# A change to a kernel

A Trainium2 kernel in raw Bass. Each change is traced through the code before it is run; then its result is given, and at the end why.

## The inputs

From the reference program:

~~~python
kernel_name = 'mk_flamingo_gated_d4_seqx_r4_ca3a4e'
~~~

The reference program's inputs, by name, type and shape:

~~~text
x: float32 [2, 1024, 256]
ctx_512: float32 [2, 64, 128]
g_xattn: float32 [4]
g_ffn: float32 [4]
L0_xattn_Wq: float32 [256, 1024]
L0_xattn_Wk: float32 [128, 1024]
L0_xattn_Wv: float32 [128, 1024]
L0_xattn_Wo: float32 [1024, 256]
L0_xattn_bo: float32 [256]
L0_ffn_Wr: float32 [256, 8]
L0_ffn_W1: float32 [8, 256, 1024]
L0_ffn_W2: float32 [8, 1024, 256]
L1_xattn_Wq: float32 [256, 256]
L1_xattn_bq: float32 [256]
L1_xattn_Wk: float32 [128, 256]
L1_xattn_bk: float32 [256]
L1_xattn_Wv: float32 [128, 256]
L1_xattn_bv: float32 [256]
L1_ffn_base_W: float32 [256, 256]
L1_ffn_base_b: float32 [256]
L1_ffn_disc_mu: float32 [8, 256]
L1_ffn_disc_sigma: float32 [8, 256]
L1_ffn_down_W: float32 [8, 256, 64]
L1_ffn_down_b: float32 [8, 64]
L1_ffn_up_W: float32 [8, 64, 256]
L1_ffn_up_b: float32 [8, 256]
L1_ffn_conv_W: float32 [8, 256, 256]
L1_ffn_conv_b: float32 [8, 256]
L2_xattn_Wq: float32 [256, 256]
L2_xattn_Wkv: float32 [512, 128]
L2_xattn_Wo: float32 [256, 256]
L2_ffn_U1: float32 [256, 64]
L2_ffn_V1: float32 [64, 1024]
L2_ffn_b1: float32 [1024]
L2_ffn_U2: float32 [1024, 64]
L2_ffn_V2: float32 [64, 256]
L2_ffn_b2: float32 [256]
L3_xattn_ln1_g: float32 [256]
L3_xattn_ln1_b: float32 [256]
L3_xattn_ln2_g: float32 [256]
L3_xattn_ln2_b: float32 [256]
L3_xattn_a1_wq: float32 [16, 256, 32]
L3_xattn_a1_wk: float32 [16, 256, 32]
L3_xattn_a1_wv: float32 [16, 256, 32]
L3_xattn_a1_li1_w: float32 [512, 256]
L3_xattn_a1_li1_b: float32 [256]
L3_xattn_a1_lnx_g: float32 [256]
L3_xattn_a1_lnx_b: float32 [256]
L3_xattn_a1_lny_g: float32 [256]
L3_xattn_a1_lny_b: float32 [256]
L3_xattn_a1_ln3_g: float32 [256]
L3_xattn_a1_ln3_b: float32 [256]
L3_xattn_a1_li2_w: float32 [256, 1024]
L3_xattn_a1_li2_b: float32 [1024]
L3_xattn_a1_li3_w: float32 [1024, 256]
L3_xattn_a1_li3_b: float32 [256]
L3_xattn_a2_wq: float32 [16, 256, 32]
L3_xattn_a2_wk: float32 [16, 128, 32]
L3_xattn_a2_wv: float32 [16, 128, 32]
L3_xattn_a2_li1_w: float32 [512, 256]
L3_xattn_a2_li1_b: float32 [256]
L3_xattn_a2_lnx_g: float32 [256]
L3_xattn_a2_lnx_b: float32 [256]
L3_xattn_a2_lny_g: float32 [128]
L3_xattn_a2_lny_b: float32 [128]
L3_xattn_a2_ln3_g: float32 [256]
L3_xattn_a2_ln3_b: float32 [256]
L3_xattn_a2_li2_w: float32 [256, 1024]
L3_xattn_a2_li2_b: float32 [1024]
L3_xattn_a2_li3_w: float32 [1024, 256]
L3_xattn_a2_li3_b: float32 [256]
L3_ffn_ln_gamma: float32 [256]
L3_ffn_ln_beta: float32 [256]
L3_ffn_router_w: float32 [256, 8]
L3_ffn_gate_up_w: float32 [8, 256, 2048]
L3_ffn_down_w: float32 [8, 1024, 256]
L3_ffn_shared_gate_up_w: float32 [256, 512]
L3_ffn_shared_down_w: float32 [256, 256]
~~~

## The kernel

This version passes the check below. Parts that the changes do not touch are left out, as marked.

~~~python
from contextlib import ExitStack
import concourse.bass as bass
from concourse import mybir
F32 = mybir.dt.float32
I32 = mybir.dt.int32
BF16 = mybir.dt.bfloat16
ALU = mybir.AluOpType
ACT = mybir.ActivationFunctionType
AX_X = mybir.AxisListType.X
P = 128
D = 256
DC = D // P
B = 2
T = 2048
TILES = T // P
PAIRS = TILES // 2
# ... lines 17 to 20 left out
FC = FF // P
E = 8
PAIR = 2 * P
# ... lines 24 to 28 left out
def named_semaphores(nc, stage):
    taken = []
    def sem(name):
        taken.append(nc.alloc_semaphore(f"{stage}_{name}"))
        return taken[-1]
    def clear_semaphores():
        nc.clear_and_free_semaphores(taken)
        nc.all_engine_barrier()
    return sem, clear_semaphores
def make_core(nc, ctx):
    def sb(name, shape, dtype=F32):
        return ctx.enter_context(nc.sbuf_tensor(name, shape, dtype))
    return {
        "nc": nc,
        "x": sb("x_tokens", [P, TILES, D]),
        "xt": sb("x_features", [P, DC, T]),
        "xn": sb("xn_tokens", [P, TILES, D]),
# ... lines 46 to 51 left out
        "ps": ctx.enter_context(nc.psum_tensor("banks", [P, 8, 512], F32)),
    }
def plan_weights(core, area, name, make):
# ... lines 55 to 60 left out
        part = core["areas"][area][0:shape[0], used:used + size]
# ... lines 62 to 69 left out
    return loads, core["nc"].alloc_semaphore(f"{name}_weights_in"), 16 * len(loads), needed
def fetch(sp, plan):
    loads, weights_in, _, _ = plan
    for dst, src in loads:
        sp.dma_start(dst, src).then_inc(weights_in, 16)
def tiles_of(tensor):
    return lambda i: tensor[:, i, :]
def pair_of(tensor, j):
    return tensor[:, 2 * j:2 * j + 2, :].rearrange("p u d -> p (u d)")
# ... lines 79 to 94 left out
        last = eng.tensor_tensor(y, t, y, ALU.mult)
# ... lines 96 to 111 left out
def layer_norm(core, ctx, sem, name, on_vector=False, two_pairs=False):
    nc, ps = core["nc"], core["ps"]
    def sb(part, shape):
        return ctx.enter_context(nc.sbuf_tensor(f"{name}_{part}", shape, F32))
# ... lines 116 to 158 left out
    def turn(pe, j, src, bank=7):
# ... lines 160 to 167 left out
    def store(act, j, dsts, bank=7):
# ... lines 169 to 180 left out
def opening(core, a, ctx, sem):
    nc, ps = core["nc"], core["ps"]
    def sb(name, shape):
        return ctx.enter_context(nc.sbuf_tensor(f"open_{name}", shape, F32))
# ... lines 185 to 239 left out
            nc.vector.tensor_scalar(core["xn"][:, i, :], core["x"][:, i, :], mv[:, i, 0:1], rs[:, i:i + 1],
                                    ALU.subtract, ALU.mult).then_inc(x_normalised, 1)
# ... lines 242 to 260 left out
def stage_attention(core, a, name, width, scale, plan, following, source, out_tile, gate, bias,
                    norm_out, context, opens=False):
    nc, ps = core["nc"], core["ps"]
# ... lines 264 to 272 left out
    with ExitStack() as ctx:
        def sb(part, shape):
            return ctx.enter_context(nc.sbuf_tensor(f"{name}_{part}", shape, F32))
        _, weights_in, weights_total, (finish, bias_row, gb) = plan
        wq_t, wo, turns, wk, wv = finish(sb)
        sem, clear_semaphores = named_semaphores(nc, name)
# ... lines 279 to 282 left out
        bias_made, bias_added = sem("bias_made"), sem("bias_added")
        scores_ready, centred, exped = sem("scores_ready"), sem("centred"), sem("exped")
        probs_ready, probs_turned, probs_stored = sem("probs_ready"), sem("probs_turned"), sem("probs_stored")
        out_ready, out_added = sem("out_ready"), sem("out_added")
# ... lines 287 to 289 left out
        norm_measure, norm_root, norm_normalise, norm_turn, norm_store, norm_stored = layer_norm(core, ctx, sem, name + "_norm")
# ... lines 291 to 294 left out
        if narrow:
# ... lines 296 to 298 left out
            heads = sb("heads", [P, 2, chunks, P])
# ... lines 300 to 317 left out
        before = opening(core, a, ctx, sem) if opens else {}
        with nc.Block() as block:
            @block.sync
            def _(sp):
                if opens:
                    before["sync"](sp)
                    fetch(sp, plan)
                fetch(sp, following)
# ... lines 326 to 399 left out
                                last = nc.tensor.matmul(ps[:, 2 * (i % 2) + h, :], core["xt"][:, dc, i * P:(i + 1) * P],
                                                        fold_q[:, b, dc, h * 512:(h + 1) * 512],
                                                        start=(dc == 0), stop=(dc == DC - 1))
# ... lines 403 to 450 left out
                        norm_turn(pe, (i - TURN) // 2, tiles_of(core["xn"]))
# ... lines 452 to 488 left out
            def _(dve):
# ... lines 490 to 522 left out
                for i in range(TILES + OUT + 2):
# ... lines 524 to 544 left out
                        norm_normalise(dve, (i - OUT - 2) // 2, out_tile, tiles_of(core["xn"]))
                    if OUT <= i < TILES + OUT:
                        k = i - OUT
                        dve.wait_ge(out_ready, k + 1)
                        if bias:
                            dve.wait_ge(bias_added, k // 2 + 1)
                        out = ps[:, 6, 0:D]
                        if gate is None:
                            nc.vector.tensor_tensor(out_tile(k), out, out_tile(k), ALU.add).then_inc(out_added, 1)
                        else:
                            nc.vector.scalar_tensor_tensor(out_tile(k), out, gate, out_tile(k), ALU.mult,
                                                           ALU.add).then_inc(out_added, 1)
# ... lines 557 to 559 left out
        clear_semaphores()
def attention_weights(a, layout, bias, norm_out):
    def make(carve):
        loads, finish = layout(carve)
        bias_row, gb = carve([P, D]), carve([P, 2, DC])
# ... lines 565 to 589 left out
def experts_weights(a, router, affine=None, shared=None):
    def make(carve):
        wr, gb, s1, s2 = carve([P, DC, E]), None, None, None
        loads = [(wr[:, :, :], a[router].rearrange("(c p) e -> p c e", p=P))]
        if affine:
            gb = carve([P, 2, DC])
# ... lines 596 to 602 left out
def stage_experts(core, a, name, *, top, full, half, capacity, plan, following, w1, w2, swiglu, gate,
                  norm_behind=True):
    nc, ps = core["nc"], core["ps"]
# ... lines 606 to 611 left out
    with ExitStack() as ctx:
        def sb(part, shape, dtype=F32):
            return ctx.enter_context(nc.sbuf_tensor(f"{name}_{part}", shape, dtype))
        sem, clear_semaphores = named_semaphores(nc, name)
# ... lines 616 to 627 left out
        out_ready, y_stored = sem("out_ready"), sem("y_stored")
        gathered, added = [sem(f"gathered{q}") for q in range(4)], sem("added")
        if norm_behind:
            norm_measure, norm_root, norm_normalise, norm_turn, norm_store, norm_stored = layer_norm(core, ctx, sem, name + "_norm", on_vector=True, two_pairs=True)
# ... lines 632 to 661 left out
        w1_sb = sb("w1", [P, 2, DC, WIDE])
# ... lines 663 to 666 left out
        ht = sb("ht", [P, 2, FC, PAIR])
        yt = sb("yt", [P, 2, 2, D])
        yg = sb("yg", [P, 4, D])
        _, weights_in, weights_total, (wr, gb, s1, s2) = plan
# ... lines 671 to 703 left out
        with nc.Block() as block:
            @block.sync
            def _(sp):
# ... lines 707 to 720 left out
                def load(jj, p, before, size, after):
# ... lines 722 to 728 left out
                    if later(t - 1):
                        sp.wait_ge(out_ready, t - 2)
# ... lines 731 to 742 left out
                sp.wait_ge(out_ready, tiles - 2)
# ... lines 744 to 784 left out
            def _(pe):
                pe.wait_ge(weights_in, weights_total)
                for g in range(T // 512):
                    for dc in range(DC):
                        last = nc.tensor.matmul(ps[0:E, g, :], wr[:, dc, :], core["xt"][:, dc, g * 512:(g + 1) * 512],
                                                start=(dc == 0), stop=(dc == DC - 1))
# ... lines 791 to 852 left out
                def output(jj, p, size):
# ... lines 854 to 863 left out
                    last.then_inc(out_ready, 1)
# ... lines 865 to 876 left out
                        norm_turn(pe, j, tiles_of(core["xn"]))
            @block.scalar
            def _(act):
                act.wait_ge(weights_in, weights_total)
# ... lines 881 to 901 left out
                def activate(jj, p, size):
                    t = 2 * jj + p
                    for f in range(FC):
# ... lines 905 to 907 left out
                        else:
                            act.wait_ge(hid_ready, FC * t + (f + 1))
                            if f == 0 and later(t):
                                act.wait_ge(out_ready, t - 1)
                            nc.scalar.activation(ht[:, p, f, :], ps[:, f % 4, 0:PAIR], ACT.Relu).then_inc(hid_stored, 1)
                def store_y(jj, p, size):
                    t = 2 * jj + p
                    act.wait_ge(out_ready, t + 1)
# ... lines 916 to 932 left out
            def _(dve):
# ... lines 934 to 1081 left out
                if shared:
# ... lines 1083 to 1093 left out
                    for j in range(PAIRS + 1):
# ... lines 1095 to 1099 left out
                        if j >= 1:
                            q = j - 1
                            dve.wait_ge(s_out_ready, j)
                            x2 = core["x"][:, 2 * q:2 * q + 2, :].rearrange("p u d -> p (u d)")
                            stt(x2, ps[:, 3 + q % 2, :], gate, x2, ALU.mult, ALU.add).then_inc(s_added, 1)
                if swiglu:
# ... lines 1106 to 1108 left out
                    def multiply(t, p, f, size):
                        dve.wait_ge(silued, FC * t + (f + 1))
                        if f == 0 and later(t):
                            dve.wait_ge(out_ready, t - 1)
                        tt(ht[:, p, f, 0:size], sg[:, f % 4, 0:size], ps[:, f % 4, PAIR:PAIR + size], ALU.mult).then_inc(hid_stored, 1)
# ... lines 1114 to 1131 left out
        clear_semaphores()
# ... lines 1133 to 1142 left out
def stage_one_head(core, a, plan, following):
    nc, ps = core["nc"], core["ps"]
    gate = core["gate_attn"][:, 1:2]
    BK = B * KEYS
    with ExitStack() as ctx:
        _, weights_in, weights_total, (wq, wq_t, wk, wv, bq, bk, bv) = plan
        def sb(part, shape):
            return ctx.enter_context(nc.sbuf_tensor(f"l1a_{part}", shape, F32))
        sem, clear_semaphores = named_semaphores(nc, "l1a")
# ... lines 1152 to 1156 left out
        out_ready, out_added = sem("out_ready"), sem("out_added")
        norm_measure, norm_root, norm_normalise, norm_turn, norm_store, norm_stored = layer_norm(core, ctx, sem, "l1a_norm", on_vector=True, two_pairs=True)
# ... lines 1159 to 1167 left out
        with nc.Block() as block:
            @block.sync
            def _(sp):
                fetch(sp, following)
            @block.gpsimd
            def _(pool):
                nc.gpsimd.memset(ex[:, :, :, :, :], 0.0).then_inc(zeroed, 1)
            @block.tensor
            def _(pe):
                pe.wait_ge(weights_in, weights_total)
# ... lines 1178 to 1198 left out
                for j in range(PAIRS + 4):
# ... lines 1200 to 1221 left out
                        norm_turn(pe, j - 4, tiles_of(core["xn"]))
                    if 2 <= j <= PAIRS + 1:
                        k = j - 2
                        pe.wait_ge(probs_stored, k + 1)
                        if k >= 2:
                            pe.wait_ge(out_added, k - 1)
# ... lines 1228 to 1230 left out
                        last.then_inc(out_ready, 1)
            @block.scalar
            def _(act):
                act.wait_ge(w_ready, 1)
                copy_bank(nc, wq_t[:, :, :].rearrange("p c d -> p (c d)"), ps[:, 0, :]).then_inc(w_stored, 1)
                act.wait_ge(kv_ready, 1)
                for ec in range(DC):
                    last = nc.scalar.activation(keys_t[:, ec, :], ps[:, 1, ec * BK:(ec + 1) * BK], ACT.Identity,
                                                bias=bk[:, ec:ec + 1])
                last.then_inc(kv_stored, 1)
                act.wait_ge(fold_ready, 1)
                copy_bank(nc, fold_q[:, :, :].rearrange("p c k -> p (c k)"), ps[:, 3, 0:DC * BK]).then_inc(fold_stored, 1)
                copy_bank(nc, score_bias[:, :], ps[:, 4, 0:BK]).then_inc(fold_stored, 1)
                for j in range(PAIRS + 4):
                    if j < PAIRS:
                        act.wait_ge(centred, j + 1)
                        nc.scalar.activation(own(j), own(j), ACT.Exp).then_inc(exped, 1)
                    if 1 <= j <= PAIRS:
                        k = j - 1
                        act.wait_ge(probs_turned, k + 1)
                        if k >= 2:
                            act.wait_ge(out_ready, k - 1)
                        copy_bank(nc, pt[:, k % 2, :], ps[:, 4, 0:PAIR]).then_inc(probs_stored, 1)
                    if j >= 4:
                        norm_store(act, j - 4, [(core["xt"], None, None)])
            @block.vector
            def _(dve):
                dve.wait_ge(weights_in, weights_total)
# ... lines 1259 to 1263 left out
                for j in range(PAIRS + 4):
# ... lines 1265 to 1286 left out
                    if 2 <= j <= PAIRS + 1:
                        k = j - 2
                        dve.wait_ge(out_ready, k + 1)
                        x2 = pair_of(core["x"], k)
                        nc.vector.scalar_tensor_tensor(x2, ps[:, 5 + k % 2, :], gate, x2, ALU.mult,
                                                       ALU.add).then_inc(out_added, 1)
# ... lines 1293 to 1295 left out
        clear_semaphores()
# ... lines 1297 to 1309 left out
def stage_adapter(core, a, plan, following):
    nc, ps = core["nc"], core["ps"]
    gate = core["gate_ffn"][:, 1:2]
    R = 64
    with ExitStack() as ctx:
        _, weights_in, weights_total, (base, base_row, mu, sigma, down_b, up_b, conv_b) = plan
        def sb(part, shape, dtype=F32):
            return ctx.enter_context(nc.sbuf_tensor(f"l1f_{part}", shape, dtype))
        sem, clear_semaphores = named_semaphores(nc, "l1f")
# ... lines 1319 to 1323 left out
        const_made, bias_added = sem("const_made"), sem("bias_added")
        hid_ready, hid_stored, out_ready, out_added = sem("hid_ready"), sem("hid_stored"), sem("out_ready"), sem("out_added")
        norm_measure, norm_root, norm_normalise, norm_turn, norm_store, norm_stored = layer_norm(core, ctx, sem, "l1f_norm", on_vector=True, two_pairs=True)
# ... lines 1327 to 1345 left out
        ht = sb("ht", [P, 2, PAIR])
# ... lines 1347 to 1377 left out
        with nc.Block() as block:
            @block.sync
            def _(sp):
                fetch(sp, following)
            @block.gpsimd
            def _(pool):
# ... lines 1384 to 1402 left out
                for j in range(PAIRS):
# ... lines 1404 to 1406 left out
                    last.then_inc(bias_added, 1)
            @block.tensor
            def _(pe):
# ... lines 1410 to 1438 left out
                for j in range(PAIRS + 3):
# ... lines 1440 to 1448 left out
                    if 1 <= j <= PAIRS:
                        k = j - 1
                        pe.wait_ge(hid_stored, k + 1)
                        if k >= 2:
                            pe.wait_ge(out_added, k - 1)
# ... lines 1454 to 1457 left out
                                nc.tensor.matmul(out, core["xt"][:, dc, i * P:(i + 1) * P], base_t[:, dc, :],
                                                 start=(dc == 0), stop=False)
                            last = nc.tensor.matmul(out, ht[:, k % 2, u * P:(u + 1) * P], fold[:, k // (PAIRS // B), :],
                                                    start=False, stop=True)
                        last.then_inc(out_ready, 1)
                    if j >= 3:
                        norm_turn(pe, j - 3, tiles_of(core["xn"]))
            @block.scalar
            def _(act):
# ... lines 1467 to 1471 left out
                nc.scalar.activation(junk[:, 0:1], core["xt"][:, 0, 0:1], ACT.Copy).then_inc(squares_made, 1)
# ... lines 1473 to 1485 left out
                for j in range(PAIRS + 3):
                    if j < PAIRS:
                        act.wait_ge(hid_ready, j + 1)
                        if j >= 2:
                            act.wait_ge(out_ready, j - 1)
# ... lines 1491 to 1495 left out
            def _(dve):
                tt, ts = nc.vector.tensor_tensor, nc.vector.tensor_scalar
                dve.wait_ge(weights_in, weights_total)
# ... lines 1499 to 1542 left out
                for j in range(PAIRS + 3):
                    if 2 <= j <= PAIRS + 1:
                        k = j - 2
                        dve.wait_ge(out_ready, k + 1)
                        dve.wait_ge(bias_added, k + 1)
                        x2 = pair_of(core["x"], k)
                        nc.vector.scalar_tensor_tensor(x2, ps[:, 4 + k % 2, :], gate, x2, ALU.mult,
                                                       ALU.add).then_inc(out_added, 1)
# ... lines 1551 to 1553 left out
        clear_semaphores()
# ... lines 1555 to 1568 left out
def low_rank_weights(a):
    R = 64
    def make(carve):
        u1, v1 = carve([P, DC, P]), carve([P, FF])
        u2, v2 = carve([P, FC, P]), carve([P, D])
        b1, b2 = carve([P, FC]), carve([P, D])
# ... lines 1575 to 1579 left out
def stage_low_rank(core, a, plan, following):
    nc, ps = core["nc"], core["ps"]
    gate = core["gate_ffn"][:, 2:3]
    R = 64
    with ExitStack() as ctx:
        _, weights_in, weights_total, (u1, v1, u2, v2, b1, b2) = plan
        def sb(part, shape):
            return ctx.enter_context(nc.sbuf_tensor(f"l2f_{part}", shape, F32))
        sem, clear_semaphores = named_semaphores(nc, "l2f")
        zeroed, bias_made, bias_added = sem("zeroed"), sem("bias_made"), sem("bias_added")
        p_ready, p_stored, hid_ready, hid_stored = sem("p_ready"), sem("p_stored"), sem("hid_ready"), sem("hid_stored")
        q_ready, q_stored, out_ready, out_added = sem("q_ready"), sem("q_stored"), sem("out_ready"), sem("out_added")
        norm_measure, norm_root, norm_normalise, norm_turn, norm_store, norm_stored = layer_norm(core, ctx, sem, "l2f_norm", on_vector=True)
        pr = sb("pr", [P, 2, PAIR])
        ht = sb("ht", [P, 2, FC, PAIR])
        qr = sb("qr", [P, 2, PAIR])
        with nc.Block() as block:
            @block.sync
            def _(sp):
                fetch(sp, following)
            @block.gpsimd
            def _(pool):
                for n, padding in enumerate((u1[:, :, R:P], v1[R:P, :], u2[:, :, R:P], v2[R:P, :])):
                    if n >= 1:
                        pool.wait_ge(zeroed, n)
                    nc.gpsimd.memset(padding, 0.0).then_inc(zeroed, 1)
                pool.wait_ge(zeroed, 4)
                pool.wait_ge(bias_made, 1)
                for j in range(PAIRS):
                    for u in range(2):
                        i = 2 * j + u
                        last = nc.gpsimd.tensor_tensor(core["x"][:, i, :], core["x"][:, i, :], b2[:, :], ALU.add)
                    last.then_inc(bias_added, 1)
            @block.tensor
            def _(pe):
                pe.wait_ge(weights_in, weights_total)
# ... lines 1616 to 1620 left out
                        last = nc.tensor.matmul(ps[:, 6 + j % 2, 0:PAIR], u1[:, dc, :], core["xt"][:, dc, PAIR * j:PAIR * (j + 1)],
                                                start=(dc == 0), stop=(dc == DC - 1))
# ... lines 1623 to 1631 left out
                def output(k):
                    pe.wait_ge(q_stored, k + 1)
                    if k >= 1:
                        pe.wait_ge(out_added, k)
# ... lines 1636 to 1638 left out
                    last.then_inc(out_ready, 1)
# ... lines 1640 to 1656 left out
            def _(act):
                act.wait_ge(weights_in, weights_total)
# ... lines 1659 to 1664 left out
                for j in range(PAIRS + 1):
                    if j + 1 < PAIRS:
                        store_p(j + 1)
                    if j < PAIRS:
                        for f in range(FC):
# ... lines 1670 to 1673 left out
                            nc.scalar.activation(ht[:, j % 2, f, :], ps[:, n % 4, 0:PAIR], ACT.Gelu_apprx_tanh,
                                                 bias=b1[:, f:f + 1]).then_inc(hid_stored, 1)
                    if 1 <= j <= PAIRS:
                        k = j - 1
                        act.wait_ge(q_ready, k + 1)
                        if k >= 2:
                            act.wait_ge(out_ready, k - 1)
                        copy_bank(nc, qr[:, k % 2, :], ps[:, 4, 0:PAIR]).then_inc(q_stored, 1)
            @block.vector
            def _(dve):
                dve.wait_ge(weights_in, weights_total)
                nc.vector.tensor_scalar(b2[:, :], b2[:, :], gate, None, ALU.mult).then_inc(bias_made, 1)
                for j in range(PAIRS):
                    dve.wait_ge(out_ready, j + 1)
                    dve.wait_ge(bias_added, j + 1)
                    x2 = pair_of(core["x"], j)
                    nc.vector.scalar_tensor_tensor(x2, ps[:, 5, :], gate, x2, ALU.mult, ALU.add).then_inc(out_added, 1)
                    dve.drain()
                    norm_measure(dve, j, tiles_of(core["x"]))
                    norm_normalise(dve, j, tiles_of(core["x"]), tiles_of(core["xn"]))
        clear_semaphores()
L3_HEADS, L3_WIDTH = 16, 32
GROUP = P // L3_WIDTH
GROUPS = L3_HEADS // GROUP
# ... lines 1698 to 1701 left out
        return nc.dram_tensor(name, shape, dtype, kind="Internal").ap()
# ... lines 1703 to 1706 left out
def self_project_weights(a):
    HD = L3_HEADS * L3_WIDTH
    def make(carve):
        wq, wk, wv = carve([P, DC, HD]), carve([P, DC, HD]), carve([P, DC, HD])
        ln1 = carve([P, 2, D])
        gb = carve([P, 4, DC])
# ... lines 1713 to 1722 left out
def place_entries(nc, ctx):
# ... lines 1724 to 1726 left out
    return [nc.alloc_semaphore("l3_loaded0"), nc.alloc_semaphore("l3_loaded1")], stack, values
def load_entry(sp, scratch, entry, n, p):
    q_k_parts, v_scratch, _ = scratch
# ... lines 1730 to 1736 left out
    sp.dma_start(values[:, p], v_scratch[bass.ds(n, 1)].rearrange("a p c n -> p (a c) n")).then_inc(loaded[p], 16)
def stage_self_project(core, a, x1, scratch, entry, plan):
    nc, ps = core["nc"], core["ps"]
    q_k_parts, v_scratch, out_scratch = scratch
    HD = L3_HEADS * L3_WIDTH
    BANKS = HD // PAIR
    with ExitStack() as ctx:
        _, weights_in, weights_total, (wq, wk, wv, ln1, gb) = plan
        def sb(part, shape, dtype=F32):
            return ctx.enter_context(nc.sbuf_tensor(f"l3p_{part}", shape, dtype))
        sem, clear_semaphores = named_semaphores(nc, "l3p")
# ... lines 1748 to 1751 left out
        norm1_measure, norm1_root, norm1_normalise, norm1_turn, norm1_store, norm1_stored = layer_norm(core, ctx, sem, "l3p_norm1", on_vector=True)
        norm2_measure, norm2_root, norm2_normalise, norm2_turn, norm2_store, norm2_stored = layer_norm(core, ctx, sem, "l3p_norm2", on_vector=True)
# ... lines 1754 to 1759 left out
        with nc.Block() as block:
            @block.sync
            def _(sp):
                total = [0, 0]
                for k in range(PAIRS):
                    b, p, at = k // (PAIRS // B), k % 2, (k % (PAIRS // B)) * PAIR
# ... lines 1766 to 1793 left out
            def _(pool):
                for k in range(PAIRS):
                    for m in range(2 * BANKS):
                        pool.wait_ge(mid_made, 2 * BANKS * k + m + 1)
                        nc.gpsimd.tensor_tensor(parts[k % 2][2][:, m, :], rest[:, m, :], parts[k % 2][1][:, m, :],
                                                ALU.subtract).then_inc(low_made, 1)
            @block.tensor
            def _(pe):
                pe.wait_ge(weights_in, weights_total)
                for j in range(PAIRS + 1):
                    if j < PAIRS:
                        norm2_turn(pe, j, tiles_of(core["xn"]))
                    if j >= 1:
                        k = j - 1
                        pe.wait_ge(norm2_stored, k + 1)
                        for m in range(2 * BANKS):
                            w, src = (wq, core["xt"]) if m < BANKS else (wk, yt)
# ... lines 1811 to 1828 left out
            def _(act):
                act.wait_ge(weights_in, weights_total)
# ... lines 1831 to 1840 left out
                for j in range(PAIRS + 1):
                    if j < PAIRS:
                        norm2_store(act, j, [(core["xt"], gb[:, 0, :], gb[:, 1, :]), (yt, gb[:, 2, :], gb[:, 3, :])])
# ... lines 1844 to 1854 left out
            def _(dve):
                def remainder(k, m):
                    n = 2 * BANKS * k + m
                    dve.wait_ge(high_made, n + 1)
                    if k >= 1:
                        dve.wait_ge(low_made, n - 2 * BANKS + 1)
                    nc.vector.scalar_tensor_tensor(rest[:, m, :], ps[:, m, :], L3_WIDTH ** -0.5 if m < BANKS else 1.0,
                                                   parts[k % 2][0][:, m, :], ALU.mult, ALU.subtract).then_inc(rest_made, 1)
                dve.wait_ge(weights_in, weights_total)
                def both_norms(j):
                    norm1_measure(dve, j, tiles_of(core["xn"]))
                    norm1_normalise(dve, j, tiles_of(core["xn"]), tiles_of(x1))
                    affine_rows(nc, dve, x1[:, 2 * j:2 * j + 2, :], ln1)
                    norm2_measure(dve, j, tiles_of(x1))
                    norm2_normalise(dve, j, tiles_of(x1), tiles_of(core["xn"]))
                both_norms(0)
                both_norms(1)
                for k in range(PAIRS):
                    if k + 2 < PAIRS:
                        both_norms(k + 2)
                    for m in range(2 * BANKS):
                        remainder(k, m)
        clear_semaphores()
def affine_rows(nc, dve, pair, gb):
    for k, op in enumerate((ALU.mult, ALU.add)):
        dve.drain()
        nc.vector.tensor_tensor(pair, pair, gb[:, k, :].unsqueeze(1).to_broadcast([P, 2, D]), op)
    dve.drain()
def stage_self_attention(core, scratch, entry, following):
    nc, ps = core["nc"], core["ps"]
    q_k_parts, v_scratch, out_scratch = scratch
# ... lines 1886 to 1905 left out
    with ExitStack() as ctx:
        def sb(part, shape, dtype=F32):
            return ctx.enter_context(nc.sbuf_tensor(f"l3s_{part}", shape, dtype))
# ... lines 1909 to 1912 left out
        ex = ([core["xn"][:, 4 * n:4 * n + 4, :].rearrange("p a d -> p (a d)") for n in range(4)]
              + [core["xt"][:, n // 2, TOK * (n % 2):TOK * (n % 2 + 1)] for n in range(4)])
        fetch(nc.sync, following)
        with nc.Fori(0, ENTRIES // BODY) as jj:
            sem, clear_semaphores = named_semaphores(nc, "l3s")
            scores_ready, measured, exped, inverted = sem("scores_ready"), sem("measured"), sem("exped"), sem("inverted")
            masked, turned, stored = sem("masked"), sem("turned"), [sem("stored0"), sem("stored1")]
            out_ready, out_stored = sem("out_ready"), sem("out_stored")
            out_sent = [sem(f"out_sent{e}") for e in range(BODY)]
            with nc.Block() as block:
                @block.sync
                def _(sp):
                    load_entry(sp, scratch, entry, BODY * jj + 1, 1)
                    for e in range(BODY):
                        sp.wait_ge(out_ready, KC * (e + 1))
                        if e < BODY - 1:
                            load_entry(sp, scratch, entry, BODY * jj + e + 2, e % 2)
                        sp.wait_ge(out_stored, KC * (e + 1))
                        sp.dma_start(out_scratch[bass.ds(BODY * jj + e, 1)].rearrange("a p n -> p (a n)"),
                                     heads_out[:, e % 2, :]).then_inc(out_sent[e], 16)
                    for e in range(BODY):
                        sp.wait_ge(out_sent[e], 16)
                @block.gpsimd
                def _(pool):
                    for v in range(BODY * UNITS):
                        si = tile_of(v)
                        pool.wait_ge(inverted, v + 1)
                        nc.gpsimd.tensor_tensor(ex[v % RING][:, si * P:], ex[v % RING][:, si * P:],
                                                sm[:, v % RING:v % RING + 1].to_broadcast([P, TOK - si * P]), ALU.mult)
                        pool.drain()
                        nc.gpsimd.affine_select(out=ex[v % RING][:, si * P:(si + 1) * P], in_=ex[v % RING][:, si * P:(si + 1) * P],
                                                compare_op=ALU.is_gt, fill=0.0, base=0, pattern=[[1, P]],
                                                channel_multiplier=-1).then_inc(masked, 1)
                @block.tensor
                def _(pe):
# ... lines 1948 to 1974 left out
                    def output(w, q):
# ... lines 1976 to 1989 left out
                        if chunks and chunks[-1] == ends_at(si):
                            last.then_inc(out_ready, 1)
# ... lines 1992 to 2001 left out
                def store_turned(eng, op, v, side):
# ... lines 2003 to 2005 left out
                    for g, (u, c0, size) in enumerate(groups):
# ... lines 2007 to 2010 left out
                        if w >= 2:
                            eng.wait_ge(out_ready, w - 1)
# ... lines 2013 to 2020 left out
                def _(act):
                    for v in range(BODY * UNITS + OUT):
                        if v >= STORE:
                            store_turned(act, nc.scalar, v - STORE, 0)
                        if v < BODY * UNITS:
                            act.wait_ge(measured, v + 1)
                            if v >= RING:
                                act.wait_ge(turned, BANKFULS * ((v - RING) // UNITS) + groups_through((v - RING) % UNITS))
                            nc.scalar.activation(ex[v % RING][:, :], ps[:, 2 * (v % 2):2 * (v % 2) + 2, :].rearrange("p a n -> p (a n)"),
                                                 ACT.Exp, bias=mx[:, v % RING:v % RING + 1],
                                                 accum_out=sm[:, v % RING:v % RING + 1]).then_inc(exped, 1)
                        if v >= OUT and (v - OUT) % R == R - 1:
                            w = (v - OUT) // R
                            act.wait_ge(out_ready, w + 1)
                            si = ORDER[w % KC]
                            if w % KC == 0 and w // KC >= 2:
                                act.wait_ge(out_sent[w // KC - 2], 16)
                            copy_bank(nc, heads_out[:, w // KC % 2, si * P:(si + 1) * P],
                                      ps[:, 6 + w % 2, 0:P]).then_inc(out_stored, 1)
                @block.vector
                def _(dve):
                    for v in range(BODY * UNITS + OUT):
                        if v < BODY * UNITS:
                            dve.wait_ge(scores_ready, v + 1)
                            nc.vector.tensor_reduce(mx[:, v % RING:v % RING + 1],
                                                    ps[:, 2 * (v % 2):2 * (v % 2) + 2, :].rearrange("p a n -> p (a n)"),
                                                    AX_X, ALU.max, negate=True).then_inc(measured, 1)
                        if v >= STORE:
                            store_turned(dve, nc.vector, v - STORE, 1)
                        if 1 <= v <= BODY * UNITS:
                            dve.wait_ge(exped, v)
                            nc.vector.reciprocal(sm[:, (v - 1) % RING:(v - 1) % RING + 1],
                                                 sm[:, (v - 1) % RING:(v - 1) % RING + 1]).then_inc(inverted, 1)
            clear_semaphores()
        nc.sync.wait_ge(loaded[0], 16 * LOADS * (ENTRIES // 2 + 1))
        nc.all_engine_barrier()
def self_out_weights(a):
    def make(carve):
        w = carve([P, GROUPS, D])
        bias_row = carve([P, D])
        gb = carve([P, 2, DC])
        loads = [(w[:, :, :], a["L3_xattn_a1_li1_w"].rearrange("(g p) n -> p g n", p=P)),
                 (bias_row[:, :], rows(a["L3_xattn_a1_li1_b"])),
# ... lines 2064 to 2133 stand in the diff
        w3, b3 = carve([P, FC, D]), carve([P, D])
        gb, ln2 = carve([P, 2, DC]), None
        loads = [(w2[:, :, :], a[pfx + "li2_w"].rearrange("(c p) n -> p c n", p=P)), (b2[:, :], columns(a[pfx + "li2_b"])),
                 (w3[:, :, :], a[pfx + "li3_w"].rearrange("(c p) n -> p c n", p=P)), (b3[:, :], rows(a[pfx + "li3_b"]))]
        if second:
            loads += [(gb[:, k, :], columns(a["L3_ffn_" + n])) for k, n in enumerate(("ln_gamma", "ln_beta"))]
        else:
            ln2 = carve([P, 2, D])
            loads += [(gb[:, k, :], columns(a["L3_xattn_a2_lnx_" + n])) for k, n in enumerate("gb")]
# ... lines 2143 to 2152 stand in the diff
            return ctx.enter_context(nc.sbuf_tensor(f"{name}_{part}", shape, F32))
# ... lines 2154 to 2159 stand in the diff
        def x1_tile(i):
            return x1[:, i, :]
        whole, middle = (tiles_of(core["x"]), tiles_of(core["xn"])) if second else (x1_tile, x1_tile)
# ... lines 2163 to 2173 stand in the diff
                    pool.drain()
                    for u in range(2):
                        i = 2 * j + u
                        last = nc.gpsimd.tensor_tensor(xo[:, i, :], xo[:, i, :], b3[:, :], ALU.add)
# ... lines 2178 to 2186 stand in the diff
                                pe.wait_ge(hid_stored, n - 3)
                            for dc in range(DC):
                                last = nc.tensor.matmul(ps[:, n % 4, 0:PAIR], w2[:, dc, f * P:(f + 1) * P],
                                                        core["xt"][:, dc, PAIR * j:PAIR * (j + 1)],
                                                        start=(dc == 0), stop=(dc == DC - 1))
                            last.then_inc(hid_ready, 1)
                    if j >= 3:
                        norm2_turn(pe, j - 3, tiles_of(core["xn"]))
# ... lines 2195 to 2209 stand in the diff
                        for f in range(FC):
                            n = FC * j + f
                            act.wait_ge(hid_ready, n + 1)
                            if f == 0 and j >= 2:
                                act.wait_ge(out_ready, j - 1)
                            nc.scalar.activation(ht[:, j % 2, f, :], ps[:, n % 4, 0:PAIR], ACT.Gelu,
# ... lines 2216 to 2235 stand in the diff
                    if second:
                        dve.drain()
                    else:
                        affine_rows(nc, dve, x1[:, 2 * j:2 * j + 2, :], ln2)
                    norm2_measure(dve, j, middle)
                    norm2_normalise(dve, j, middle, tiles_of(core["xn"]))
        clear_semaphores()
def layout_l3(a):
    def layout(carve):
        HD = L3_HEADS * L3_WIDTH
        wq, wk, wv, wo = carve([P, DC, HD]), carve([P, HD]), carve([P, HD]), carve([P, HD // P, D])
        by_head = [(wk[:, :], a["L3_xattn_a2_wk"]), (wv[:, :], a["L3_xattn_a2_wv"])]
        by_head += [(wq[:, c, :], a["L3_xattn_a2_wq"][:, c * P:(c + 1) * P, :]) for c in range(DC)]
        loads = [(dst.rearrange("p (h d) -> p h d", h=L3_HEADS), src.rearrange("h p d -> p h d")) for dst, src in by_head]
        loads += [(wo[:, :, :], a["L3_xattn_a2_li1_w"].rearrange("(c p) n -> p c n", p=P))]
        def finish(sb):
            wq_t = sb("wq_t", [P, HD // P, D])
            turns = [([wq[:, dc, c * P:(c + 1) * P] for c in (2 * q, 2 * q + 1) for dc in range(DC)],
                      wq_t[:, 2 * q:2 * q + 2, :].rearrange("p c d -> p (c d)")) for q in range(2)]
            return wq_t, wo, turns, wk, wv
        return loads, finish
    return layout
def layer_3(core, a, plans):
    nc = core["nc"]
    scratch = self_attention_scratch(nc)
    with ExitStack() as ctx:
        x1 = ctx.enter_context(nc.sbuf_tensor("l3_x1", [P, TILES, D], F32))
        with ExitStack() as entries_ctx:
            entry = place_entries(nc, entries_ctx)
# ... lines 2265 to 2272 stand in the diff
    stage_experts(core, a, "l3f", top=2, full=TOP2_FULL, half=TOP2_HALF, capacity=None, plan=plans["l3f"], following=None,
                  w1="L3_ffn_gate_up_w", w2="L3_ffn_down_w", swiglu=True, gate=core["gate_ffn"][:, 3:4],
                  norm_behind=False)
def build_program(nc, a, out):
    a = dict(a, out=out)
    with ExitStack() as ctx:
        ctx.enter_context(nc.allow_non_contiguous_dma(reason="vectors of up to 1024 values, one per partition"))
        core = make_core(nc, ctx)
        makes = {
            "l0f": experts_weights(a, "L0_ffn_Wr"),
            "l1a": one_head_weights(a),
            "l1f": adapter_weights(a),
            "l2a": attention_weights(a, layout_l2(a), None, None),
            "l2f": low_rank_weights(a),
            "l3p": self_project_weights(a),
            "l3o": self_out_weights(a),
            "l3m1": mlp_weights(a, "L3_xattn_a1_", False),
            "l3a": attention_weights(a, layout_l3(a), "L3_xattn_a2_li1_b", ("L3_xattn_a2_ln3_g", "L3_xattn_a2_ln3_b")),
# ... lines 2291 to 2294 left out
        plans = {name: plan_weights(core, n % 2, name, make) for n, (name, make) in enumerate(makes.items())}
        with ExitStack() as first_ctx:
            def carve(shape):
                return first_ctx.enter_context(nc.sbuf_tensor(f"l0a_weights{nc.next_id()}", shape, F32))
            loads, needed = attention_weights(a, layout_l0(a), "L0_xattn_bo", None)(carve)
            plan = (loads, nc.alloc_semaphore("l0a_weights_in"), 16 * len(loads), needed)
            stage_attention(core, a, "l0a", 64, 64 ** -0.5, plan, plans["l0f"], tiles_of(core["x"]), tiles_of(core["x"]),
                            core["gate_attn"][:, 0:1], True, None, core["ctx_t"], opens=True)
        stage_experts(core, a, "l0f", top=1, full=E, half=0, capacity=T // E, plan=plans["l0f"], following=plans["l1a"],
                      w1="L0_ffn_W1", w2="L0_ffn_W2", swiglu=False, gate=core["gate_ffn"][:, 0:1])
        stage_one_head(core, a, plans["l1a"], plans["l1f"])
        stage_adapter(core, a, plans["l1f"], plans["l2a"])
        stage_attention(core, a, "l2a", 16, 16 ** -0.5, plans["l2a"], plans["l2f"], tiles_of(core["x"]), tiles_of(core["x"]),
                        core["gate_attn"][:, 2:3], None, None, core["ctx_t"])
        stage_low_rank(core, a, plans["l2f"], plans["l3p"])
        layer_3(core, a, plans)
# ... lines 2311 to 2324 left out
def kernel(**inputs):
# ... lines 2326 to 2331 left out
    for name in _INS:
        array = _np.ascontiguousarray(inputs[name])
        arrays[f"in_{name}_dram"] = array
        args[name] = nc.dram_tensor(f"in_{name}_dram", array.shape, _mybir.dt.from_np(array.dtype),
# ... lines 2336 to 2340 left out
~~~

## The check

Each version is built for the chip and then run in the instruction-level simulator with its race detector on. The run must end, and the outputs must be finite and agree with the reference within bounds. A version can fail by a data race, a semaphore race, a deadlock, NaN or inf, wrong values, a read of memory that it has not written, or a refusal by the build. The simulator fills memory that was never written with NaN and refuses most reads of bytes that still belong to an earlier tile. The race detector takes semaphore waits and drains, with what follows from them, as order. Queue order serves between TensorE's matmuls and transposes, except in the row-tile case below; on another engine it does not order a compute instruction's write after an earlier compute instruction's read, whatever the distance. It also counts as data races, when nothing orders them, two engines on one PSUM bank and 32-partition quadrant, reads included; two matmuls from different row tiles of one tiling mode into one bank and quadrant; and two Pool instructions in which different Q7 cores both read or both write the same 16 partitions, the cores being counted from each operand's start partition. A wait on an engine's compute instruction covers its earlier compute instructions. Most reads of SBUF or PSUM bytes last written under another tensor's name are refused, padding included.

## Change 1, to the kernel above

~~~diff
--- before.py
+++ after.py
@@ -2064,70 +2064,6 @@
                  (gb[:, 0, :], columns(a["L3_xattn_a1_ln3_g"])), (gb[:, 1, :], columns(a["L3_xattn_a1_ln3_b"]))]
         return loads, (w, bias_row, gb)
     return make
-def stage_self_out(core, a, x1, xo, scratch, plan, following):
-    nc, ps = core["nc"], core["ps"]
-    q_k_parts, v_scratch, out_scratch = scratch
-    G = GROUPS
-    with ExitStack() as ctx:
-        _, weights_in, weights_total, (w, bias_row, gb) = plan
-        def sb(part, shape):
-            return ctx.enter_context(nc.sbuf_tensor(f"l3o_{part}", shape, F32))
-        sem, clear_semaphores = named_semaphores(nc, "l3o")
-        bias_added, out_ready, out_added = sem("bias_added"), sem("out_ready"), sem("out_added")
-        heads_in = [sem(f"heads_in{j}") for j in range(PAIRS)]
-        norm_measure, norm_root, norm_normalise, norm_turn, norm_store, norm_stored = layer_norm(core, ctx, sem, "l3o_norm", on_vector=True)
-        heads = sb("heads", [P, 4, G, PAIR])
-        def xo_tile(i):
-            return xo[:, i, :]
-        with nc.Block() as block:
-            @block.sync
-            def _(sp):
-                for j in range(PAIRS):
-                    b, at = j // (PAIRS // B), (j % (PAIRS // B)) * PAIR
-                    if j >= 4:
-                        sp.wait_ge(out_ready, j - 3)
-                    sp.dma_start(heads[:, j % 4], out_scratch[b * G:(b + 1) * G, :, at:at + PAIR].rearrange("g p n -> p g n")
-                                 ).then_inc(heads_in[j], 16)
-                    if j == 3:
-                        fetch(sp, following)
-            @block.gpsimd
-            def _(pool):
-                pool.wait_ge(weights_in, weights_total)
-                for j in range(PAIRS):
-                    for u in range(2):
-                        last = nc.gpsimd.tensor_tensor(xo_tile(2 * j + u), x1[:, 2 * j + u, :], bias_row[:, :], ALU.add)
-                    last.then_inc(bias_added, 1)
-            @block.tensor
-            def _(pe):
-                pe.wait_ge(weights_in, weights_total)
-                for j in range(PAIRS + 2):
-                    if j < PAIRS:
-                        pe.wait_ge(heads_in[j], 16)
-                        if j >= 2:
-                            pe.wait_ge(out_added, j - 1)
-                        for u in range(2):
-                            for g in range(G):
-                                last = nc.tensor.matmul(ps[:, j % 2, u * D:(u + 1) * D], heads[:, j % 4, g, u * P:(u + 1) * P],
-                                                        w[:, g, :], start=(g == 0), stop=(g == G - 1))
-                        last.then_inc(out_ready, 1)
-                    if j >= 2:
-                        norm_turn(pe, j - 2, tiles_of(core["xn"]))
-            @block.scalar
-            def _(act):
-                act.wait_ge(weights_in, weights_total)
-                for j in range(PAIRS):
-                    norm_store(act, j, [(core["xt"], gb[:, 0, :], gb[:, 1, :])])
-            @block.vector
-            def _(dve):
-                for j in range(PAIRS):
-                    dve.wait_ge(out_ready, j + 1)
-                    dve.wait_ge(bias_added, j + 1)
-                    x2 = pair_of(xo, j)
-                    nc.vector.tensor_tensor(x2, ps[:, j % 2, :], x2, ALU.add).then_inc(out_added, 1)
-                    dve.drain()
-                    norm_measure(dve, j, xo_tile)
-                    norm_normalise(dve, j, xo_tile, tiles_of(core["xn"]))
-        clear_semaphores()
 def mlp_weights(a, pfx, second):
     def make(carve):
         w2, b2 = carve([P, DC, FF]), carve([P, FC])
@@ -2143,10 +2079,11 @@
             loads += [(ln2[:, k, :], rows(a["L3_xattn_ln2_" + n])) for k, n in enumerate("gb")]
         return loads, (w2, b2, w3, b3, gb, ln2)
     return make
-def stage_mlp(core, x1, xo, second, plan, following):
+def stage_mlp(core, x1, xo, second, plan, following, front=None, heads_scratch=None):
     nc, ps = core["nc"], core["ps"]
     name = "l3m2" if second else "l3m1"
     gate = core["gate_attn"][:, 3:4]
+    ring = 1 if front else 2
     with ExitStack() as ctx:
         _, weights_in, weights_total, (w2, b2, w3, b3, gb, ln2) = plan
         def sb(part, shape):
@@ -2154,6 +2091,12 @@
         sem, clear_semaphores = named_semaphores(nc, name)
         summed, hid_ready, hid_stored = sem("summed"), sem("hid_ready"), sem("hid_stored")
         out_ready, out_added = sem("out_ready"), sem("out_added")
+        if front:
+            _, front_in, front_total, (w1, b1, front_gb) = front
+            bias_added, front_ready, front_added = sem("bias_added"), sem("front_ready"), sem("front_added")
+            heads_in = [sem(f"heads_in{j}") for j in range(PAIRS)]
+            norm0_measure, norm0_root, norm0_normalise, norm0_turn, norm0_store, norm0_stored = layer_norm(core, ctx, sem, name + "_norm0", on_vector=True)
+            heads = sb("heads", [P, 4, GROUPS, PAIR])
         norm1_measure, norm1_root, norm1_normalise, norm1_turn, norm1_store, norm1_stored = layer_norm(core, ctx, sem, name + "_norm1", on_vector=True)
         norm2_measure, norm2_root, norm2_normalise, norm2_turn, norm2_store, norm2_stored = layer_norm(core, ctx, sem, name + "_norm2", on_vector=True)
         ht = sb("ht", [P, 2, FC, PAIR])
@@ -2163,11 +2106,29 @@
         with nc.Block() as block:
             @block.sync
             def _(sp):
+                if front:
+                    for j in range(PAIRS):
+                        b, at = j // (PAIRS // B), (j % (PAIRS // B)) * PAIR
+                        if j >= 4:
+                            sp.wait_ge(front_ready, j - 3)
+                        sp.dma_start(heads[:, j % 4], heads_scratch[b * GROUPS:(b + 1) * GROUPS, :, at:at + PAIR]
+                                     .rearrange("g p n -> p g n")).then_inc(heads_in[j], 16)
+                        if j == 1:
+                            fetch(sp, plan)
+                    sp.wait_ge(front_ready, PAIRS)
                 fetch(sp, following)
             @block.gpsimd
             def _(pool):
+                if front:
+                    pool.wait_ge(front_in, front_total)
+                    for j in range(PAIRS):
+                        for u in range(2):
+                            last = nc.gpsimd.tensor_tensor(xo[:, 2 * j + u, :], x1[:, 2 * j + u, :], b1[:, :], ALU.add)
+                        last.then_inc(bias_added, 1)
                 pool.wait_ge(weights_in, weights_total)
                 for j in range(PAIRS):
+                    if front:
+                        pool.wait_ge(norm0_stored, j + 1)
                     for u in range(2):
                         i = 2 * j + u
                         nc.gpsimd.tensor_tensor(xo[:, i, :], xo[:, i, :], x1[:, i, :], ALU.add)
@@ -2178,9 +2139,27 @@
                     last.then_inc(summed, 1)
             @block.tensor
             def _(pe):
+                def front_product(j):
+                    pe.wait_ge(heads_in[j], 16)
+                    if j >= 1:
+                        pe.wait_ge(front_added, j)
+                    for u in range(2):
+                        for g in range(GROUPS):
+                            last = nc.tensor.matmul(ps[:, 5, u * D:(u + 1) * D], heads[:, j % 4, g, u * P:(u + 1) * P],
+                                                    w1[:, g, :], start=(g == 0), stop=(g == GROUPS - 1))
+                    last.then_inc(front_ready, 1)
+                if front:
+                    pe.wait_ge(front_in, front_total)
+                    front_product(0)
+                    front_product(1)
+                    norm0_turn(pe, 0, tiles_of(core["xn"]), bank=6)
                 pe.wait_ge(weights_in, weights_total)
                 for j in range(PAIRS + 3):
+                    if front and j + 2 < PAIRS:
+                        front_product(j + 2)
                     if j < PAIRS:
+                        if front:
+                            pe.wait_ge(norm0_stored, j + 1)
                         for f in range(FC):
                             n = FC * j + f
                             if n >= 4:
@@ -2195,15 +2174,20 @@
                     if 1 <= j <= PAIRS:
                         k = j - 1
                         pe.wait_ge(hid_stored, FC * (k + 1))
-                        if k >= 2:
-                            pe.wait_ge(out_added, k - 1)
+                        if k >= ring:
+                            pe.wait_ge(out_added, k - ring + 1)
                         for u in range(2):
                             for f in range(FC):
-                                last = nc.tensor.matmul(ps[:, 4 + k % 2, u * D:(u + 1) * D], ht[:, k % 2, f, u * P:(u + 1) * P],
+                                last = nc.tensor.matmul(ps[:, 4 + k % ring, u * D:(u + 1) * D], ht[:, k % 2, f, u * P:(u + 1) * P],
                                                         w3[:, f, :], start=(f == 0), stop=(f == FC - 1))
                         last.then_inc(out_ready, 1)
+                    if front and j + 1 < PAIRS:
+                        norm0_turn(pe, j + 1, tiles_of(core["xn"]), bank=6)
             @block.scalar
             def _(act):
+                if front:
+                    act.wait_ge(front_in, front_total)
+                    norm0_store(act, 0, [(core["xt"], front_gb[:, 0, :], front_gb[:, 1, :])], bank=6)
                 act.wait_ge(weights_in, weights_total)
                 for j in range(PAIRS + 3):
                     if j < PAIRS:
@@ -2216,20 +2200,35 @@
                                                  bias=b2[:, f:f + 1]).then_inc(hid_stored, 1)
                     if j >= 3:
                         norm2_store(act, j - 3, [(core["xt"], gb[:, 0, :], gb[:, 1, :])])
+                    if front and j + 1 < PAIRS:
+                        norm0_store(act, j + 1, [(core["xt"], front_gb[:, 0, :], front_gb[:, 1, :])], bank=6)
             @block.vector
             def _(dve):
+                def front_sum(j):
+                    dve.wait_ge(front_ready, j + 1)
+                    dve.wait_ge(bias_added, j + 1)
+                    xo2 = pair_of(xo, j)
+                    nc.vector.tensor_tensor(xo2, ps[:, 5, :], xo2, ALU.add).then_inc(front_added, 1)
+                    dve.drain()
+                    norm0_measure(dve, j, tiles_of(xo))
+                    norm0_normalise(dve, j, tiles_of(xo), tiles_of(core["xn"]))
+                if front:
+                    front_sum(0)
+                    front_sum(1)
                 dve.wait_ge(weights_in, weights_total)
                 for j in range(PAIRS):
+                    if front and j + 2 < PAIRS:
+                        front_sum(j + 2)
                     dve.wait_ge(out_ready, j + 1)
                     dve.wait_ge(summed, j + 1)
                     xo2 = pair_of(xo, j)
                     if second:
-                        nc.vector.tensor_tensor(xo2, ps[:, 4 + j % 2, :], xo2, ALU.add).then_inc(out_added, 1)
+                        nc.vector.tensor_tensor(xo2, ps[:, 4 + j % ring, :], xo2, ALU.add).then_inc(out_added, 1)
                         dve.drain()
                         x2 = pair_of(core["x"], j)
                         nc.vector.scalar_tensor_tensor(x2, xo2, gate, x2, ALU.mult, ALU.add)
                     else:
-                        nc.vector.tensor_tensor(pair_of(x1, j), ps[:, 4 + j % 2, :], xo2, ALU.add).then_inc(out_added, 1)
+                        nc.vector.tensor_tensor(pair_of(x1, j), ps[:, 4 + j % ring, :], xo2, ALU.add).then_inc(out_added, 1)
                     dve.drain()
                     norm1_measure(dve, j, whole)
                     norm1_normalise(dve, j, whole, middle)
@@ -2265,8 +2264,7 @@
             stage_self_project(core, a, x1, scratch, entry, plans["l3p"])
             stage_self_attention(core, scratch, entry, plans["l3o"])
         xo = ctx.enter_context(nc.sbuf_tensor("l3_xo", [P, TILES, D], F32))
-        stage_self_out(core, a, x1, xo, scratch, plans["l3o"], plans["l3m1"])
-        stage_mlp(core, x1, xo, False, plans["l3m1"], plans["l3a"])
+        stage_mlp(core, x1, xo, False, plans["l3m1"], plans["l3a"], plans["l3o"], scratch[2])
         stage_attention(core, a, "l3a", 32, 32 ** -0.5, plans["l3a"], plans["l3m2"], tiles_of(x1), tiles_of(xo),
                         None, True, True, core["ctx_norm_t"])
         stage_mlp(core, x1, xo, True, plans["l3m2"], plans["l3f"])
~~~

### Trace

Step 1. The hunks in order.
- Hunk 1 removes `stage_self_out`: its block, its semaphores, its `heads` buffer, PSUM banks 0 and 1, and its own `fetch(sp, following)` of l3m1.
- Hunk 2 gives `stage_mlp` the arguments `front` and `heads_scratch`, and `ring` (1 with a front, else 2).
- Hunk 3 unpacks `front` into `w1, b1, front_gb` and adds `bias_added`, `front_ready`, `front_added`, eight `heads_in`, a norm0 set, and `heads` [P, 4, GROUPS, PAIR].
- Hunk 4, SP: heads loads, `fetch(sp, plan)` at j == 1, a wait on `front_ready` 8, then `fetch(sp, following)`. Pool: xo = x1 + b1 per pair, and a wait on `norm0_stored` before the later adds.
- Hunk 5, PE: `front_product` into bank 5, norm0 turns in bank 6, and waits on `norm0_stored` before the hidden products.
- Hunk 6, PE and ACT: output bank 4 + k % ring, `norm0_turn(j + 1)`, `norm0_store(0)`.
- Hunk 7, ACT and DVE: `norm0_store(j + 1)`, `front_sum`, and `% ring` indices.
- Hunk 8, `layer_3`: one call with plan l3m1, following l3a, front l3o, heads_scratch `scratch[2]`.

Step 2. Are the heads loads sound? There are 4 slots. Loads 0 to 3 go out without a wait; load 4 waits `front_ready` 1, which follows `front_product(0)`, the last reader of slot 0. Load 7 waits `front_ready` 4, the last reader of slot 3. Each load has its own semaphore, so a wait of 16 means the data has landed. These loads close.

Step 3. Can the start deadlock? `front_product(0)` needs heads 0. `front_product(1)` needs `front_added` 1, which `front_sum(0)` gives after `front_ready` 1 and `bias_added` 1. `norm0_turn(0)` follows on what `front_sum(0)` normalised. At j = 0 `front_product(2)` needs `front_added` 2, from `front_sum(1)`, which DVE runs before its loop. The start moves.

Step 4. A middle trip: at PE j = 3 `front_product(5)` waits `front_added` 5. That is `front_sum(4)`, at DVE trip 2, after DVE trip 1 has taken `out_ready` 2. PE issues output(1), the second increment, at j = 2. At PE j = 1 `front_product(3)` needs `front_sum(2)`, which stands before the `out_ready` 1 wait in DVE trip 0. Output(k) with ring 1 waits `out_added` k; for k = 1 that is DVE trip 0, fed by `out_ready` 1 and `summed` 1. Pool's `summed` 1 needs `norm0_stored` 1, which ACT supplies before its loop. At the end, `front_product(7)` stands at PE j = 5 and `norm0_turn(7)` at j = 6. No cycle shows.

Step 5. Do PSUM banks meet? Hidden products use 0 to 3, the output 4, the front 5, norm0 6 and norm2 the default 7. Bank 5 is rewritten only after `front_added` j, bank 4 only after `out_added` k. Each reuse of 4 and 5 is thus held by a wait. The waits inside `turn` and `store` are left out, so bank 6's handover cannot be read here.

Step 6. xo, x1, xn and xt. Pool writes xo pair j, DVE takes it after `bias_added` j + 1. Pool's later `xo + x1` waits `norm0_stored` j + 1, which follows normalisation by DVE of the same pair. DVE writes x1 pair j only after `summed` j + 1, behind Pool's read of it. `norm0_store(j + 1)` writes xt pair j + 1, and the hidden product of that pair waits `norm0_stored` j + 2. `norm2_store(j - 3)` writes a pair whose hidden products are already behind `out_ready`. All of these hold.

Step 7. Where do the weights lie? `plan_weights(core, n % 2, name, make)` numbers the makes. l3p is 5, l3o 6, l3m1 7, l3a 8, so l3o and l3a take area 0, l3p and l3m1 area 1. `fetch(sp, plan)` puts l3m1 over l3p's weights, whose stage has ended. That fetch is clean.

Step 8. What of `fetch(sp, following)`, which writes l3a into area 0, where `w1, b1, front_gb` live? Formerly l3o's stage had ended with `clear_semaphores()` and its barrier before this fetch was issued. Now its guard is `sp.wait_ge(front_ready, PAIRS)`. That covers the eight front products, thus every read of `w1`. It does not name the readers of `front_gb` (ACT) or `b1` (Pool).

Step 9. Do the bytes overlap? `self_out_weights` carves w (4 * 256 = 1024 floats), bias_row (256), gb (4): floats 0–1023, 1024–1279, 1280–1283. The carve takes `used:used + size`; its start is in left-out lines, but two areas alternating means each plan reuses its area. `layout_l3` carves wq first (2 * 512 = 1024 floats), then wk (512): 1024–1535. wk therefore covers both b1 and `front_gb`, and wk is the first entry of `by_head`, hence the first DMA of the fetch.

Step 10. Does anything order ACT's read before it? `front_ready` 8 is incremented by `front_product(7)` at PE j = 5. After it, PE issues `norm0_turn(6)` at the end of j = 5 and `norm0_turn(7)` at the end of j = 6. ACT's `norm0_store(7)` reads `front_gb[:, 0, :]` and `front_gb[:, 1, :]` after that. `norm0_turn(7)` needs `front_sum(7)`, which itself waits `front_ready` 8. So the read is always after the increment that releases the DMA, and no semaphore joins the two. The wk load may land first, giving pair 7 wrong scale and shift as well. This one stays open: it is a write against unordered reads.

Step 11. Pool's read of b1 for pair 7 is likewise not covered: `front_product(7)` waits `front_added` 7, which implies `bias_added` 7 only. Pool normally runs ahead, but nothing orders that last read before the DMA.

Step 12. Space: `heads` adds 4 * 4 * 256 * 4 = 16 KiB per partition beside `ht`; the total cannot be formed from the printed lines.

Step 13. Weighing: queues, banks and token buffers hold. The fetch of l3a over l3o's area, guarded only by PE's progress, conflicts with ACT's reads of `front_gb` on every schedule, and with Pool's last read of b1. Wrong values could follow from the same fault, but the detector should report the unordered accesses first. The forecast is a data race.

Verdict before the run: it fails with a data race (chance of passing: 5 in 100).

### Result

The version failed with a data race.

~~~text
RaceCondition: Single-core race (core 0)
WRITE(weights0) without proper synchronization with prior op READ(weights0) which is Activation instruction #1103, but this WRITE is only synchronized with Activation instructions through #1096. The current op is SDMA packets on HWDGE queue of SP (qSPDynamicHW) engines 0,1,2,3,4,5,6,7,8,9,10,11,12,13,14,15 (#358 on engine 0).
Prior Instruction I-12694 : ACT Activation wait:S[l3m1_l3m1_norm0_turned]>=6 out=[dt.float32@x_features_set+1280:[[4096, 128], [1, 256]]] in=[dt.float32@banks_set+3072:[[4096, 128], [1, 256]], dt.float32@weights0_set+1282:[[3400, 128], [1, 1]], dt.float32@weights0_set+1280:[[3400, 128], [1, 1]], 0] func=ActivationFunctionType.Identity 
Current Instruction I-11993 :  SP DMACopy wait:S[l3m1_front_ready]>=8 out=[dt.float32@weights0_set+1024:[[3400, 128], [32, 16], [1, 32]]] in=[dt.float32@in_L3_xattn_a2_wk_dram_set:[[32, 128], [4096, 16], [1, 32]]] queue=qSPDynamicHW mode=Copy oob_is_err=True cce_op=AluOpType.bypass single_packet=False ant_dge_precooked=True  update:S[l3a_weights_in]+=16
~~~

## Trying a fix

Steps 8 to 11 found this. DMA #358 writes wk from weights0+1024 after `front_ready` 8; Activation #1103, norm0 pair 5, still reads `front_gb` at 1280 and 1282. The guard must cover ACT's last store, Pool's last `b1` read and PE's `w1` reads; `norm0_stored` 8 does.

~~~diff
--- before.py
+++ after.py
@@ -2116,5 +2116,5 @@
                         if j == 1:
                             fetch(sp, plan)
-                    sp.wait_ge(front_ready, PAIRS)
+                    sp.wait_ge(norm0_stored, PAIRS)
                 fetch(sp, following)
             @block.gpsimd
~~~

`norm0_stored` 8 follows ACT's last use of `front_gb`. Through `norm0_turn(7)` and `front_sum(7)` it also follows `bias_added` 8 and `front_ready` 8, so the reads of `b1` and `w1` are covered. SP has issued everything the block needs by then, so no cycle arises, and no buffer or semaphore is added. The remaining risk is a fault hidden behind this one, likely in the left-out norm lines or bank 6. Chance of passing: 88 in 100.

The patched version passed the check.

The pass confirms that `norm0_stored` 8 orders the l3a load behind the reads of the bytes it overwrites; the version was not run on a chip. The patch cures the fault and gives up only that load's overlap with the work between `front_ready` 8 and `norm0_stored` 8, which includes hidden products as well as norm0 stores. The cause cites "Steps 8 to 11", but step 11 is false: `front_ready` 8 already covered Pool's `b1` reads. Where `norm0_stored` is incremented was a guess at left-out lines.

## Why change 1 failed

The deciding rule is the checker's: between engines, only waits, drains and what follows from them give order, and PE's progress says nothing of ACT's later reads. Before the change, `clear_semaphores()`, with `all_engine_barrier()`, ended l3o ahead of this fetch. A chip could be harmed too: the Trainium skill's overview calls unsynchronised access to the same memory a real hazard, so late pairs could take `wk` values as scale or shift (not run).

The trace in hindsight. Steps 8 to 10 decided it. Step 10 followed only pair 7. PE meets `norm0_stored` 5 at j = 4, before `front_product(7)`, so pairs 0 to 4 are ordered; the reported read is pair 5, the first not covered, and 6 and 7 follow.

Step 11 is false: "nothing orders that last read before the DMA". Pool issues all `bias_added` adds before any `summed`. `front_product(7)` waits `front_added` 7, whose `front_sum(6)` follows DVE's wait for `summed` 4. That covers the last `b1` read. Step 13 repeats the error with "and with Pool's last read of b1".

Step 5 left bank 6's handover open on left-out lines, and step 12 the space total; the patched version's pass settles both for the check.

To carry over. When two stages merge and a barrier between them goes, list every engine that reads the old weights, and make the overwriting load's wait follow, directly or through other waits, the last read on each of them, not only the matmuls that use the main matrix.
